# A change to a kernel

A Trainium2 kernel in Tile. Each change is traced through the code before it is run; then its result is given, and at the end why.

## The kernel

This version passes the check below.

~~~python
from contextlib import ExitStack
import concourse.bass as bass
import concourse.tile as tile
from concourse import mybir
from concourse.masks import make_identity
from concourse._compat import with_exitstack
F32 = mybir.dt.float32
F16 = mybir.dt.float16
F8 = mybir.dt.float8e5
AF = mybir.ActivationFunctionType
ALU = mybir.AluOpType
C = 96
NS = 16
NJ = 3
T = 512
NK = T // 128
NBC = 2
HID = 384
RANK = 6
@with_exitstack
def tile_mamba_linear_attention_ffn(
    ctx: ExitStack,
    tc: tile.TileContext,
    x: bass.AP,
    in_proj_w: bass.AP,
    conv_w: bass.AP,
    conv_b: bass.AP,
    x_proj_w: bass.AP,
    dt_proj_w: bass.AP,
    dt_proj_b: bass.AP,
    A_log: bass.AP,
    D: bass.AP,
    out_proj_w: bass.AP,
    ln_gamma: bass.AP,
    ln_beta: bass.AP,
    Wqkv: bass.AP,
    bqkv: bass.AP,
    Wff: bass.AP,
    bff: bass.AP,
    W1: bass.AP,
    b1: bass.AP,
    W2: bass.AP,
    b2: bass.AP,
    out: bass.AP,
):
    nc = tc.nc
    B, _, L = x.shape
    NP = B // 2
    NCH = L // T
    PSUM = bass.MemoryType.PSUM
    const = ctx.enter_context(tc.tile_pool(name="const", bufs=1))
    p1 = ctx.enter_context(tc.tile_pool(name="p1", bufs=1))
    p2 = ctx.enter_context(tc.tile_pool(name="p2", bufs=2))
    pl = ctx.enter_context(tc.tile_pool(name="pl", bufs=NCH + 1))
    dram = ctx.enter_context(tc.tile_pool(name="dram", bufs=3, space=bass.MemoryType.DRAM))
    ps_a = ctx.enter_context(tc.tile_pool(name="ps_a", bufs=2, space=PSUM))
    ps_c = ctx.enter_context(tc.tile_pool(name="ps_c", bufs=1, space=PSUM))
    ps_y = ctx.enter_context(tc.tile_pool(name="ps_y", bufs=1, space=PSUM))
    ps_m = ctx.enter_context(tc.tile_pool(name="ps_m", bufs=2, space=PSUM))
    def psum():
        return ps_m.tile([128, T], F32, tag="m", name="pm")
    x_tiles = {}
    def load_x(p, c):
        t = pl.tile([C, 2, T], F32, tag="x", name="xt")
        nc.sync.dma_start(
            t, x[2 * p : 2 * p + 2, :, c * T : (c + 1) * T].rearrange("b c t -> c b t")
        )
        x_tiles[p, c] = t
    for c in range(NCH):
        load_x(0, c)
    ident = const.tile([128, 128], F32, name="ident")
    make_identity(nc, ident)
    mhalf = const.tile([128, 8], F32, name="mhalf")
    nc.vector.memset(mhalf, -0.5)
    def blocks(name, size, n, value):
        t = const.tile([C, n, size], F32, name=name)
        nc.vector.memset(t, value)
        nc.gpsimd.affine_select(
            out=t, in_=t, pattern=[[-size, n], [0, size]], compare_op=ALU.is_ge,
            fill=0.0, base=0, channel_multiplier=1,
        )
        nc.gpsimd.affine_select(
            out=t, in_=t, pattern=[[size, n], [0, size]], compare_op=ALU.is_ge,
            fill=0.0, base=size - 1, channel_multiplier=-1,
        )
        return t.rearrange("p n s -> p (n s)")
    groups = blocks("groups", 3, 32, 1.0)
    heads = blocks("heads", 16, 6, 0.25)
    sel = const.tile([C, NS, 2, 64], F32, name="sel")
    nc.vector.memset(sel, 1.0)
    nc.gpsimd.affine_select(
        out=sel, in_=sel, pattern=[[-1, NS], [-16, 2], [0, 64]], compare_op=ALU.is_equal,
        fill=0.0, base=-64, channel_multiplier=1,
    )
    ones_row = const.tile([128, 2], F32, name="ones_row")
    nc.vector.memset(ones_row, 1.0)
    gamma = const.tile([128, C], F32, name="gamma")
    beta = const.tile([128, C], F32, name="beta")
    nc.sync.dma_start(gamma, ln_gamma.unsqueeze(0).to_broadcast([128, C]))
    nc.sync.dma_start(beta, ln_beta.unsqueeze(0).to_broadcast([128, C]))
    cb = const.tile([128, NJ], F32, name="cb")
    dtb = const.tile([128, NJ], F32, name="dtb")
    dvec = const.tile([128, NJ], F32, name="dvec")
    aneg = const.tile([128, NJ, NS], F32, name="aneg")
    b1q = const.tile([128, 3], F32, name="b1q")
    b2q = const.tile([C, 1], F32, name="b2q")
    cw = const.tile([C, 2, 4], F32, name="cw")
    with nc.allow_non_contiguous_dma(reason="small per-channel vectors"):
        for h in range(2):
            rows = slice(64 * h, 64 * h + 64)
            nc.scalar.dma_start(cb[rows], conv_b.rearrange("(j p) -> p j", p=64))
            nc.scalar.dma_start(dtb[rows], dt_proj_b.rearrange("(j p) -> p j", p=64))
            nc.scalar.dma_start(dvec[rows], D.rearrange("(j p) -> p j", p=64))
            nc.scalar.dma_start(aneg[rows], A_log.rearrange("(j p) n -> p j n", p=64))
        nc.scalar.dma_start(b1q, b1.rearrange("(m p) -> p m", p=128))
        nc.scalar.dma_start(b2q, b2.unsqueeze(1))
        nc.scalar.dma_start(cw, conv_w.rearrange("(g p) o k -> p g (o k)", p=C))
    nc.scalar.activation(aneg, aneg, AF.Exp)
    nc.vector.tensor_scalar_mul(aneg, aneg, -1.0)
    wk = const.tile([C, 4, 2 * C], F32, name="wk")
    wz = const.tile([C, 2 * C], F32, name="wz")
    xpT = const.tile([128, NJ, C], F32, name="xpT")
    dtT = const.tile([2 * RANK, NJ, 128], F32, name="dtT")
    woT = const.tile([128, NJ, C], F32, name="woT")
    dd = const.tile([128, NJ, 128], F32, name="dd")
    wqkv = const.tile([C + 1, 3 * C], F32, name="wqkv")
    wqT = const.tile([C, C + 1], F32, name="wqT")
    wff = const.tile([C, C], F32, name="wff")
    bffr = const.tile([C + 1, C], F32, name="bffr")
    w1T = const.tile([C, HID], F8, name="w1T")
    w2T = const.tile([128, 3, C], F8, name="w2T")
    nc.sync.dma_start(wqkv[0:C], Wqkv)
    nc.sync.dma_start(wqkv[C : C + 1], bqkv.unsqueeze(0))
    nc.sync.dma_start(wff, Wff)
    nc.sync.dma_start(bffr[C : C + 1], bff.unsqueeze(0))
    with tc.tile_pool(name="prep", bufs=2) as prep:
        wn = prep.tile([C, 4, C], F32, tag="w", name="wn")
        nc.sync.dma_start(wn, in_proj_w.rearrange("(g p) c -> p g c", p=C))
        for k in range(4):
            ps = psum()
            for g in range(2):
                ws = prep.tile([C, C], F32, tag="ws", name="ws")
                nc.vector.tensor_scalar_mul(ws, wn[:, g, :], cw[:, g, k : k + 1])
                nc.tensor.transpose(ps[0:C, g * C : (g + 1) * C], ws, ident[0:C, 0:C])
            nc.vector.tensor_copy(wk[:, k, :], ps[0:C, 0 : 2 * C])
        ps = psum()
        for g in range(2):
            nc.tensor.transpose(ps[0:C, g * C : (g + 1) * C], wn[:, 2 + g, :], ident[0:C, 0:C])
        nc.vector.tensor_copy(wz, ps[0:C, 0 : 2 * C])
        xn = prep.tile([C, NJ, 128], F32, tag="w", name="xn")
        nc.vector.memset(xn, 0.0)
        dn = prep.tile([128, NJ, 2 * RANK], F32, tag="dn", name="dn", bufs=1)
        nc.vector.memset(dn, 0.0)
        xsrc = x_proj_w.rearrange("r (j e) -> r j e", e=64)
        with nc.allow_non_contiguous_dma(reason="small weights"):
            for h in range(2):
                cols = slice(64 * h, 64 * h + 64)
                for to, of, n in ((0, 0, RANK), (32, RANK, NS), (64, RANK + NS, NS)):
                    nc.sync.dma_start(
                        xn[to + n * h : to + n * h + n, :, cols], xsrc[of : of + n]
                    )
                nc.scalar.dma_start(
                    dn[cols, :, RANK * h : RANK * h + RANK],
                    dt_proj_w.rearrange("(j p) r -> p j r", p=64),
                )
        for j in range(NJ):
            ps = psum()
            nc.tensor.transpose(ps[:, 0:C], xn[:, j, :], ident[0:C, 0:C])
            nc.tensor.transpose(ps[0 : 2 * RANK, C : C + 128], dn[:, j, :], ident)
            nc.vector.tensor_copy(xpT[:, j, :], ps[:, 0:C])
            nc.vector.tensor_copy(dtT[:, j, :], ps[0 : 2 * RANK, C : C + 128])
            nc.vector.tensor_scalar_mul(dd[:, j, :], ident, dvec[:, j : j + 1])
        on = prep.tile([C, NJ, 2, 64], F32, tag="w", name="on")
        for h in range(2):
            nc.sync.dma_start(on[:, :, h, :], out_proj_w.rearrange("c (j e) -> c j e", e=64))
        ps = psum()
        for j in range(NJ):
            nc.tensor.transpose(
                ps[:, j * C : (j + 1) * C], on[:, j].rearrange("p h e -> p (h e)"),
                ident[0:C, 0:C],
            )
        nc.vector.tensor_copy(woT.rearrange("p j c -> p (j c)"), ps[:, 0 : NJ * C])
        ps = psum()
        nc.tensor.transpose(ps[0:C, 0 : C + 1], wqkv[:, 0:C], ident[0 : C + 1, 0 : C + 1])
        nc.vector.tensor_copy(wqT, ps[0:C, 0 : C + 1])
        w1n = prep.tile([128, 3, C], F32, tag="w", name="w1n")
        nc.sync.dma_start(w1n, W1.rearrange("(m p) c -> p m c", p=128))
        ps = psum()
        for m in range(3):
            nc.tensor.transpose(ps[0:C, m * 128 : (m + 1) * 128], w1n[:, m, :], ident)
        nc.vector.tensor_copy(w1T, ps[0:C, 0:HID], saturate=False)
        w2n = prep.tile([C, HID], F32, tag="w", name="w2n")
        nc.sync.dma_start(w2n, W2)
        ps = psum()
        for m in range(3):
            nc.tensor.transpose(
                ps[:, m * C : (m + 1) * C], w2n[:, m * 128 : (m + 1) * 128], ident[0:C, 0:C]
            )
        nc.vector.tensor_copy(
            w2T.rearrange("p m c -> p (m c)"), ps[:, 0 : 3 * C], saturate=False
        )
        b8 = prep.tile([128, 4], F8, tag="b8", name="b8", bufs=1)
        nc.vector.tensor_copy(b8[:, 0:3], b1q, saturate=False)
        nc.vector.tensor_copy(b8[0:C, 3:4], b2q, saturate=False)
        nc.vector.tensor_copy(b1q, b8[:, 0:3])
        nc.vector.tensor_copy(b2q, b8[0:C, 3:4])
    t1e = const.tile([128, 2 * NK, C + 1], F32, name="t1e")
    t1p = [const.tile([128, NK, C + 1], F32, name=f"t1p{i}") for i in range(2)]
    nc.vector.memset(t1e[:, :, C : C + 1], 1.0)
    for t in t1p:
        nc.vector.memset(t[:, :, C : C + 1], 1.0)
    def rsqrt(out_, var, eps, n):
        nc.gpsimd.tensor_scalar_add(out_, var, eps)
        nc.gpsimd.tensor_tensor(out_, out_, mhalf[0 : out_.shape[0], 0:n], op=ALU.pow)
    def norm_stats(src, n, eps, rstd, nmr, st_tag):
        mv = p2.tile([128, n, 2], F32, tag=f"mv{st_tag}", name="mv")
        for i in range(n):
            st = p2.tile([128, 6], F32, tag=f"st{st_tag}", name="st", bufs=4)
            nc.vector.bn_stats(st, src[:, i, :])
            nc.vector.bn_aggr(mv[:, i, :], st)
        rsqrt(rstd, mv[:, :, 1], eps, n)
        nc.vector.scalar_tensor_tensor(nmr, mv[:, :, 0], -1.0, rstd, ALU.mult, ALU.mult)
    def normalise(dst, src, i, rstd, nmr, q):
        nc.scalar.activation(
            dst, src, AF.Identity, bias=nmr[:, q : q + 1], scale=rstd[:, q : q + 1]
        )
    gn = {}
    def gn_begin(p):
        gn[p] = {"st": p2.tile([C, 2, NCH, 6], F32, tag="gnst", name="gnst")}
    def gn_chunk(p, c):
        for b in range(2):
            nc.vector.bn_stats(gn[p]["st"][:, b, c, :], x_tiles[p, c][:, b, :])
    def gn_end(p):
        g = gn[p]
        mv = p2.tile([C, 2, 2], F32, tag="gnmv", name="gnmv")
        for b in range(2):
            nc.vector.bn_aggr(mv[:, b, :], g["st"][:, b].rearrange("p c s -> p (c s)"))
        mean = p2.tile([C, 2], F32, tag="gnmean", name="gnmean")
        rstd = p2.tile([C, 2], F32, tag="gnrstd", name="gnrstd")
        dev = p2.tile([C, 2], F32, tag="gndev", name="gndev")
        m0 = p2.tile([C, 2], F32, tag="gnm0", name="gnm0")
        nc.vector.tensor_copy(m0, mv[:, :, 0])
        ps = psum()
        nc.tensor.matmul(ps[0:C, 0:2], lhsT=groups, rhs=m0, start=True, stop=True)
        nc.vector.tensor_scalar_mul(mean, ps[0:C, 0:2], 1.0 / 3.0)
        nc.vector.tensor_sub(dev, m0, mean)
        nc.vector.tensor_mul(dev, dev, dev)
        nc.vector.tensor_add(dev, dev, mv[:, :, 1])
        ps = psum()
        nc.tensor.matmul(ps[0:C, 0:2], lhsT=groups, rhs=dev, start=True, stop=True)
        nc.vector.tensor_scalar_mul(dev, ps[0:C, 0:2], 1.0 / 3.0)
        rsqrt(rstd, dev, 1e-5, 2)
        g["mean"], g["rstd"] = mean, rstd
    halo = {}
    def prologue(p, c, s):
        g = gn[p]
        u = p1.tile([C, 2, T + 3], F32, tag="u", name="u")
        if c == 0:
            nc.vector.memset(u[:, :, 0:3], 0.0)
        else:
            nc.vector.tensor_copy(u[:, :, 0:3], halo[0])
        for b in range(2):
            nc.vector.tensor_scalar(
                u[:, b, 3 : T + 3], x_tiles[p, c][:, b, :], g["mean"][:, b : b + 1],
                g["rstd"][:, b : b + 1], ALU.subtract, ALU.mult,
            )
        halo[0] = p2.tile([C, 2, 3], F32, tag="halo", name="halo")
        nc.vector.tensor_copy(halo[0], u[:, :, T : T + 3])
        yield
        xm = s["xm"] = p1.tile([128, NJ, T], F32, tag="xm", name="xm")
        zs = s["zs"] = p2.tile([128, NJ, T], F32, tag="zs", name="zs")
        for j in range(NJ):
            ps = psum()
            for b in range(2):
                for k in range(4):
                    nc.tensor.matmul(
                        ps[64 * b : 64 * b + 64, :], lhsT=wk[:, k, 64 * j : 64 * j + 64],
                        rhs=u[:, b, k : k + T], start=(k == 0), stop=(k == 3),
                    )
            nc.scalar.activation(xm[:, j, :], ps, AF.Silu, bias=cb[:, j : j + 1])
            yield
        for j in range(NJ):
            ps = psum()
            for b in range(2):
                nc.tensor.matmul(
                    ps[64 * b : 64 * b + 64, :], lhsT=wz[:, 64 * j : 64 * j + 64],
                    rhs=u[:, b, 3 : T + 3], start=True, stop=True,
                )
            nc.scalar.activation(zs[:, j, :], ps, AF.Silu)
        yield
        dbl = s["dbl"] = p2.tile([C, T], F32, tag="dbl", name="dbl")
        ps = psum()
        for j in range(NJ):
            nc.tensor.matmul(
                ps[0:C, :], lhsT=xpT[:, j, :], rhs=xm[:, j, :],
                start=(j == 0), stop=(j == NJ - 1),
            )
        nc.scalar.copy(dbl, ps[0:C, :])
        bd = s["bd"] = dram.tile([2 * NS, T], F32, tag="bd", name="bd")
        nc.sync.dma_start(bd, dbl[32:64, :])
        yield
        delta = s["delta"] = p2.tile([128, NJ, T], F32, tag="delta", name="delta")
        du = s["du"] = p2.tile([128, NJ, T], F32, tag="du", name="du")
        ya = p1.tile([128, NJ, T], F32, tag="ya", name="ya")
        for j in range(NJ):
            ps = psum()
            nc.tensor.matmul(
                ps, lhsT=dtT[:, j, :], rhs=dbl[0 : 2 * RANK, :], start=True, stop=True
            )
            nc.scalar.activation(ya[:, j, :], ps, AF.Abs, bias=dtb[:, j : j + 1])
            nc.vector.tensor_scalar(
                delta[:, j, :], ps, dtb[:, j : j + 1], 0.0, ALU.add, ALU.max
            )
        yield
        nc.scalar.activation(ya, ya, AF.Exp, scale=-1.0)
        nc.scalar.activation(du, ya, AF.Ln, bias=1.0)
        yield
        nc.gpsimd.tensor_add(delta, delta, ya)
        nc.vector.tensor_scalar(ya, ya, 1.0, -1.0, ALU.add, ALU.add)
        nc.gpsimd.tensor_sub(du, du, ya)
        yield
        nc.gpsimd.tensor_add(delta, delta, du)
        nc.gpsimd.tensor_mul(du, delta, xm)
        yield
    state = {}
    def scan(p, c, s, fill):
        ys = [ps_y.tile([128, T], F32, tag=f"y{j}", name=f"y{j}") for j in range(NJ)]
        for j in range(NJ):
            nc.tensor.matmul(ys[j], lhsT=dd[:, j, :], rhs=s["xm"][:, j, :], start=True, stop=False)
        last = state.get(0)
        new = p2.tile([128, NS, NJ], F32, tag="state", name="state")
        for n in range(NS):
            if n % NBC == 0:
                bb = p2.tile([128, NBC, T], F32, tag="bb", name="bb", bufs=3)
                for h in range(2):
                    nc.sync.dma_start(
                        bb[64 * h : 64 * h + 64],
                        s["bd"][NS * h + n : NS * h + n + NBC, :]
                        .unsqueeze(0)
                        .to_broadcast([64, NBC, T]),
                    )
            cc = ps_c.tile([128, T], F32, tag="cc", name="cc")
            nc.tensor.matmul(
                cc, lhsT=sel[64:C, n].rearrange("p h e -> p (h e)"), rhs=s["dbl"][64:C, :],
                start=True, stop=True,
            )
            dbu = p2.tile([128, NJ, T], F32, tag="dbu", name="dbu")
            nc.gpsimd.tensor_mul(
                dbu, s["du"], bb[:, n % NBC, :].unsqueeze(1).to_broadcast([128, NJ, T])
            )
            hs = p2.tile([128, NJ, T], F32, tag="hs", name="hs")
            for j in range(NJ):
                da = ps_a.tile([128, T], F32, tag="da", name="da")
                nc.scalar.activation(da, s["delta"][:, j, :], AF.Exp, scale=aneg[:, j, n : n + 1])
                nc.vector.tensor_tensor_scan(
                    hs[:, j, :], da, dbu[:, j, :],
                    last[:, n, j : j + 1] if c else 0.0, ALU.mult, ALU.add,
                )
            nc.scalar.copy(new[:, n, :], hs[:, :, T - 1])
            nc.vector.tensor_mul(dbu, hs, cc.unsqueeze(1).to_broadcast([128, NJ, T]))
            for j in range(NJ):
                nc.tensor.matmul(
                    ys[j], lhsT=ident, rhs=dbu[:, j, :], start=False, stop=(n == NS - 1)
                )
            fill(n)
        state[0] = new
        for j in range(NJ):
            nc.vector.tensor_mul(s["zs"][:, j, :], ys[j], s["zs"][:, j, :])
    kept = {}
    gram = {}
    def epilogue(p, c, s):
        zs = s["zs"]
        o = t1e[:, :, 0:C]
        for b in range(2):
            rows = slice(64 * b, 64 * b + 64)
            ps = psum()
            for k in range(NK):
                for j in range(NJ):
                    nc.tensor.matmul(
                        ps[:, k * C : (k + 1) * C], lhsT=zs[rows, j, k * 128 : (k + 1) * 128],
                        rhs=woT[rows, j, :], start=(j == 0), stop=(j == NJ - 1),
                    )
            nc.scalar.copy(
                o[:, b * NK : (b + 1) * NK, :],
                ps[:, 0 : NK * C].rearrange("p (k c) -> p k c", c=C),
            )
            yield
        rs = p2.tile([128, 2 * NK], F32, tag="rs0", name="rs0")
        nm = p2.tile([128, 2 * NK], F32, tag="nm0", name="nm0")
        norm_stats(o, 2 * NK, 1e-5, rs, nm, 0)
        yield
        for i in range(2 * NK):
            normalise(o[:, i, :], o[:, i, :], i, rs, nm, i)
        nc.gpsimd.tensor_mul(o, o, gamma.unsqueeze(1).to_broadcast([128, 2 * NK, C]))
        nc.gpsimd.tensor_add(o, o, beta.unsqueeze(1).to_broadcast([128, 2 * NK, C]))
        yield
        x1 = pl.tile([128, 2 * NK, C], F32, tag="x1", name="x1")
        for b in range(2):
            ps = psum()
            for k in range(NK):
                nc.tensor.transpose(
                    ps[:, k * C : (k + 1) * C], x_tiles[p, c][:, b, k * 128 : (k + 1) * 128],
                    ident[0:C, 0:C],
                )
            nc.vector.tensor_add(
                x1[:, b * NK : (b + 1) * NK, :],
                ps[:, 0 : NK * C].rearrange("p (k c) -> p k c", c=C),
                o[:, b * NK : (b + 1) * NK, :],
            )
        yield
        rs = pl.tile([128, 2 * NK], F32, tag="rs1", name="rs1")
        nm = pl.tile([128, 2 * NK], F32, tag="nm1", name="nm1")
        norm_stats(x1, 2 * NK, 1e-5, rs, nm, 1)
        kept[p, c] = (x1, rs, nm)
        yield
        for i in range(2 * NK):
            normalise(t1e[:, i, 0:C], x1[:, i, :], i, rs, nm, i)
        if c == 0:
            gram[p] = p2.tile([C + 1, 2, C + 1], F32, tag="gram", name="gram")
        for b in range(2):
            ps = psum()
            for k in range(NK):
                t = t1e[:, b * NK + k, :]
                nc.tensor.matmul(
                    ps[0 : C + 1, 0 : C + 1], lhsT=t, rhs=t, start=(k == 0), stop=(k == NK - 1)
                )
            if c == 0:
                nc.vector.tensor_copy(gram[p][:, b, :], ps[0 : C + 1, 0 : C + 1])
            else:
                nc.vector.tensor_add(gram[p][:, b, :], ps[0 : C + 1, 0 : C + 1], gram[p][:, b, :])
        yield
    attn_w = {}
    def attention_weights(p):
        w = attn_w[p] = p2.tile([C + 1, 2, C], F32, tag="attw", name="attw")
        for b in range(2):
            ps = psum()
            nc.tensor.matmul(
                ps[0 : C + 1, 0:C], lhsT=gram[p][:, b, :], rhs=wqkv[:, C : 2 * C],
                start=True, stop=True,
            )
            gk = p2.tile([C + 1, C], F32, tag="gk", name="gk")
            nc.vector.tensor_copy(gk, ps[0 : C + 1, 0:C])
            ps = psum()
            nc.tensor.matmul(
                ps[0:C, 0:C], lhsT=wqkv[:, 2 * C : 3 * C], rhs=gk, start=True, stop=True
            )
            kv = p2.tile([C, C], F32, tag="kv", name="kv")
            nc.vector.tensor_mul(kv, ps[0:C, 0:C], heads)
            ps = psum()
            nc.tensor.matmul(ps[0:C, 0:C], lhsT=kv, rhs=wff, start=True, stop=True)
            kf = p2.tile([C, C], F32, tag="kf", name="kf")
            nc.vector.tensor_copy(kf, ps[0:C, 0:C])
            ps = psum()
            nc.tensor.matmul(ps[0 : C + 1, 0:C], lhsT=wqT, rhs=kf, start=True, stop=True)
            nc.vector.tensor_copy(w[0:C, b, :], ps[0:C, 0:C])
            nc.vector.tensor_add(
                w[C : C + 1, b, :], ps[C : C + 1, 0:C], bffr[C : C + 1, :]
            )
            yield
    def finish(p, c):
        x1, rs1, nm1 = kept.pop((p, c))
        for b in range(2):
            blk = slice(b * NK, (b + 1) * NK)
            tp = t1p[b]
            for k in range(NK):
                normalise(tp[:, k, 0:C], x1[:, b * NK + k, :], k, rs1, nm1, b * NK + k)
            ps = psum()
            for k in range(NK):
                nc.tensor.transpose(ps[0 : C + 1, k * 128 : (k + 1) * 128], tp[:, k, :], ident)
            tT = p2.tile([C + 1, T], F32, tag="rows", name="tT")
            nc.scalar.copy(tT, ps[0 : C + 1, :])
            yield
            ps = psum()
            for k in range(NK):
                nc.tensor.matmul(
                    ps[:, k * C : (k + 1) * C], lhsT=tT[:, k * 128 : (k + 1) * 128],
                    rhs=attn_w[p][:, b, :], start=True, stop=True,
                )
            x1f = x1[:, blk, :].rearrange("p k c -> p (k c)")
            nc.vector.tensor_add(x1f, ps[:, 0 : NK * C], x1f)
            yield
            rs = p2.tile([128, NK], F32, tag="rs2", name="rs2")
            nm = p2.tile([128, NK], F32, tag="nm2", name="nm2")
            norm_stats(x1[:, blk, :], NK, 1e-5, rs, nm, 2)
            o2 = p1.tile([128, NK, C], F32, tag="o2", name="o2")
            for k in range(NK):
                normalise(o2[:, k, :], x1[:, b * NK + k, :], k, rs, nm, k)
            yield
            ps = psum()
            for k in range(NK):
                nc.tensor.transpose(ps[0:C, k * 128 : (k + 1) * 128], o2[:, k, :], ident)
            qT = p2.tile([C, T], F8, tag="qT", name="qT")
            nc.scalar.activation(qT, ps[0:C, :], AF.Copy, saturate=False)
            h8 = p1.tile([128, 3, T], F8, tag="h8", name="h8")
            for m in range(3):
                ps = psum()
                nc.tensor.matmul(
                    ps, lhsT=w1T[:, m * 128 : (m + 1) * 128], rhs=qT, start=True, stop=True
                )
                h16 = p2.tile([128, T], F16, tag="h16", name="h16")
                nc.scalar.copy(h16, ps)
                nc.vector.tensor_scalar(h16, h16, b1q[:, m : m + 1], 0.0, ALU.add, ALU.max)
                nc.gpsimd.tensor_copy(h8[:, m, :], h16, saturate=False)
            yield
            ps = psum()
            for m in range(3):
                nc.tensor.matmul(
                    ps[0:C, :], lhsT=w2T[:, m, :], rhs=h8[:, m, :], start=(m == 0), stop=(m == 2)
                )
            y16 = p1.tile([C, T], F16, tag="y16", name="y16")
            nc.scalar.copy(y16, ps[0:C, :])
            nc.vector.tensor_scalar(y16, y16, b2q, None, ALU.add)
            ps = psum()
            for k in range(NK):
                nc.tensor.transpose(
                    ps[0:C, k * 128 : (k + 1) * 128], x1[:, b * NK + k, :], ident
                )
            res = p2.tile([C, T], F32, tag="rows", name="res")
            nc.vector.tensor_add(res, ps[0:C, :], y16)
            nc.sync.dma_start(out[2 * p + b, :, c * T : (c + 1) * T], res)
            yield
    chunks = [(p, c) for p in range(NP) for c in range(NCH)]
    slots = {i: {} for i in range(len(chunks))}
    gn_begin(0)
    for c in range(NCH):
        gn_chunk(0, c)
    gn_end(0)
    for _ in prologue(0, 0, slots[0]):
        pass
    def beside(i):
        p, c = chunks[i]
        if i > 0:
            yield from epilogue(*chunks[i - 1], slots[i - 1])
            del slots[i - 1]
        if p + 1 < NP:
            if c == 0:
                gn_begin(p + 1)
            load_x(p + 1, c)
            gn_chunk(p + 1, c)
            if c == NCH - 1:
                gn_end(p + 1)
            yield
        if i + 1 < len(chunks):
            yield from prologue(*chunks[i + 1], slots[i + 1])
        if p > 0:
            if c == 0:
                yield from attention_weights(p - 1)
            yield from finish(p - 1, c)
    for i, (p, c) in enumerate(chunks):
        work = beside(i)
        def fill(n):
            for _ in range(2):
                next(work, None)
        scan(p, c, slots[i], fill)
        for _ in work:
            pass
    for _ in epilogue(*chunks[-1], slots[len(chunks) - 1]):
        pass
    for _ in attention_weights(NP - 1):
        pass
    for c in range(NCH):
        for _ in finish(NP - 1, c):
            pass
_INS = [
    "x",
    "L0_conv_in_proj_w",
    "L0_conv_conv_w",
    "L0_conv_conv_b",
    "L0_conv_x_proj_w",
    "L0_conv_dt_proj_w",
    "L0_conv_dt_proj_b",
    "L0_conv_A_log",
    "L0_conv_D",
    "L0_conv_out_proj_w",
    "L0_conv_ln_gamma",
    "L0_conv_ln_beta",
    "L1_attn_Wqkv",
    "L1_attn_bqkv",
    "L1_attn_Wff",
    "L1_attn_bff",
    "L1_ffn_W1",
    "L1_ffn_b1",
    "L1_ffn_W2",
    "L1_ffn_b2",
]
def kernel(**inputs):
    import numpy as _np
    import concourse.bacc as _bacc
    import concourse.tile as _tile
    from concourse import mybir as _mybir
    from concourse.bass_utils import run_bass_kernel_spmd as _run
    nc = _bacc.Bacc("TRN2", target_bir_lowering=False, num_devices=1)
    shape = inputs["x"].shape
    flat = (shape[0], shape[1], shape[2] * shape[3])
    arrays, args = {}, []
    for name in _INS:
        a = _np.ascontiguousarray(inputs[name])
        if name == "x":
            a = a.reshape(flat)
        arrays[f"in_{name}_dram"] = a
        args.append(
            nc.dram_tensor(
                f"in_{name}_dram", a.shape, _mybir.dt.from_np(a.dtype), kind="ExternalInput"
            ).ap()
        )
    args.append(nc.dram_tensor("out_0_dram", flat, _mybir.dt.float32, kind="ExternalOutput").ap())
    with _tile.TileContext(nc) as tc:
        tile_mamba_linear_attention_ffn(tc, *args)
    r = _run(nc, [arrays], core_ids=[0])
    return r.results[0]["out_0_dram"].reshape(shape)
~~~

## The check

Each version is built for the chip and then run in the instruction-level simulator with its race detector on. The run must end, and the outputs must be finite and agree with the reference within bounds. A version can fail by a data race, a semaphore race, a deadlock, NaN or inf, wrong values, a read of memory that it has not written, or a refusal by the build. The simulator fills memory that was never written with NaN and refuses most reads of bytes that still belong to an earlier tile. Tile gives a tile its slot at its first write; tiles of one tag take their slots in the order in which the code first writes them, while other ready work may be reordered; a deadlock over slots is found when the kernel is built. The race detector takes semaphore waits and drains, with what follows from them, as order. Queue order serves between TensorE's matmuls and transposes, except in the row-tile case below; on another engine it does not order a compute instruction's write after an earlier compute instruction's read, whatever the distance. It also counts as data races, when nothing orders them, two engines on one PSUM bank and 32-partition quadrant, reads included; two matmuls from different row tiles of one tiling mode into one bank and quadrant; and two Pool instructions in which different Q7 cores both read or both write the same 16 partitions, the cores being counted from each operand's start partition. A wait on an engine's compute instruction covers its earlier compute instructions. Most reads of SBUF or PSUM bytes last written under another tensor's name are refused, padding included.

## Change 1, to the kernel above

~~~diff
--- before.py
+++ after.py
@@ -59,15 +59,14 @@
     ps_m = ctx.enter_context(tc.tile_pool(name="ps_m", bufs=2, space=PSUM))
     def psum():
         return ps_m.tile([128, T], F32, tag="m", name="pm")
-    x_tiles = {}
-    def load_x(p, c):
-        t = pl.tile([C, 2, T], F32, tag="x", name="xt")
+    def load_x(p, c, tag, bufs):
+        t = p2.tile([C, 2, T], F32, tag=tag, name=tag, bufs=bufs)
         nc.sync.dma_start(
             t, x[2 * p : 2 * p + 2, :, c * T : (c + 1) * T].rearrange("b c t -> c b t")
         )
-        x_tiles[p, c] = t
-    for c in range(NCH):
-        load_x(0, c)
+        return t
+    xg = {(0, c): load_x(0, c, "xg", 2) for c in range(2)}
+    x_tiles = {(0, 0): load_x(0, 0, "x", 3)}
     ident = const.tile([128, 128], F32, name="ident")
     make_identity(nc, ident)
     mhalf = const.tile([128, 8], F32, name="mhalf")
@@ -133,77 +132,76 @@
     nc.sync.dma_start(wqkv[C : C + 1], bqkv.unsqueeze(0))
     nc.sync.dma_start(wff, Wff)
     nc.sync.dma_start(bffr[C : C + 1], bff.unsqueeze(0))
-    with tc.tile_pool(name="prep", bufs=2) as prep:
-        wn = prep.tile([C, 4, C], F32, tag="w", name="wn")
-        nc.sync.dma_start(wn, in_proj_w.rearrange("(g p) c -> p g c", p=C))
-        for k in range(4):
-            ps = psum()
-            for g in range(2):
-                ws = prep.tile([C, C], F32, tag="ws", name="ws")
-                nc.vector.tensor_scalar_mul(ws, wn[:, g, :], cw[:, g, k : k + 1])
-                nc.tensor.transpose(ps[0:C, g * C : (g + 1) * C], ws, ident[0:C, 0:C])
-            nc.vector.tensor_copy(wk[:, k, :], ps[0:C, 0 : 2 * C])
+    wn = p2.tile([C, 4, C], F32, tag="hs", name="wn")
+    nc.sync.dma_start(wn, in_proj_w.rearrange("(g p) c -> p g c", p=C))
+    for k in range(4):
         ps = psum()
         for g in range(2):
-            nc.tensor.transpose(ps[0:C, g * C : (g + 1) * C], wn[:, 2 + g, :], ident[0:C, 0:C])
-        nc.vector.tensor_copy(wz, ps[0:C, 0 : 2 * C])
-        xn = prep.tile([C, NJ, 128], F32, tag="w", name="xn")
-        nc.vector.memset(xn, 0.0)
-        dn = prep.tile([128, NJ, 2 * RANK], F32, tag="dn", name="dn", bufs=1)
-        nc.vector.memset(dn, 0.0)
-        xsrc = x_proj_w.rearrange("r (j e) -> r j e", e=64)
-        with nc.allow_non_contiguous_dma(reason="small weights"):
-            for h in range(2):
-                cols = slice(64 * h, 64 * h + 64)
-                for to, of, n in ((0, 0, RANK), (32, RANK, NS), (64, RANK + NS, NS)):
-                    nc.sync.dma_start(
-                        xn[to + n * h : to + n * h + n, :, cols], xsrc[of : of + n]
-                    )
-                nc.scalar.dma_start(
-                    dn[cols, :, RANK * h : RANK * h + RANK],
-                    dt_proj_w.rearrange("(j p) r -> p j r", p=64),
-                )
-        for j in range(NJ):
-            ps = psum()
-            nc.tensor.transpose(ps[:, 0:C], xn[:, j, :], ident[0:C, 0:C])
-            nc.tensor.transpose(ps[0 : 2 * RANK, C : C + 128], dn[:, j, :], ident)
-            nc.vector.tensor_copy(xpT[:, j, :], ps[:, 0:C])
-            nc.vector.tensor_copy(dtT[:, j, :], ps[0 : 2 * RANK, C : C + 128])
-            nc.vector.tensor_scalar_mul(dd[:, j, :], ident, dvec[:, j : j + 1])
-        on = prep.tile([C, NJ, 2, 64], F32, tag="w", name="on")
+            ws = p2.tile([C, C], F32, tag="pr", name="ws")
+            nc.vector.tensor_scalar_mul(ws, wn[:, g, :], cw[:, g, k : k + 1])
+            nc.tensor.transpose(ps[0:C, g * C : (g + 1) * C], ws, ident[0:C, 0:C])
+        nc.vector.tensor_copy(wk[:, k, :], ps[0:C, 0 : 2 * C])
+    ps = psum()
+    for g in range(2):
+        nc.tensor.transpose(ps[0:C, g * C : (g + 1) * C], wn[:, 2 + g, :], ident[0:C, 0:C])
+    nc.vector.tensor_copy(wz, ps[0:C, 0 : 2 * C])
+    xn = p2.tile([C, NJ, 128], F32, tag="hs", name="xn")
+    nc.vector.memset(xn, 0.0)
+    dn = p2.tile([128, NJ, 2 * RANK], F32, tag="dbu", name="dn", bufs=3)
+    nc.vector.memset(dn, 0.0)
+    xsrc = x_proj_w.rearrange("r (j e) -> r j e", e=64)
+    with nc.allow_non_contiguous_dma(reason="small weights"):
         for h in range(2):
-            nc.sync.dma_start(on[:, :, h, :], out_proj_w.rearrange("c (j e) -> c j e", e=64))
+            cols = slice(64 * h, 64 * h + 64)
+            for to, of, n in ((0, 0, RANK), (32, RANK, NS), (64, RANK + NS, NS)):
+                nc.sync.dma_start(
+                    xn[to + n * h : to + n * h + n, :, cols], xsrc[of : of + n]
+                )
+            nc.scalar.dma_start(
+                dn[cols, :, RANK * h : RANK * h + RANK],
+                dt_proj_w.rearrange("(j p) r -> p j r", p=64),
+            )
+    for j in range(NJ):
         ps = psum()
-        for j in range(NJ):
-            nc.tensor.transpose(
-                ps[:, j * C : (j + 1) * C], on[:, j].rearrange("p h e -> p (h e)"),
-                ident[0:C, 0:C],
-            )
-        nc.vector.tensor_copy(woT.rearrange("p j c -> p (j c)"), ps[:, 0 : NJ * C])
-        ps = psum()
-        nc.tensor.transpose(ps[0:C, 0 : C + 1], wqkv[:, 0:C], ident[0 : C + 1, 0 : C + 1])
-        nc.vector.tensor_copy(wqT, ps[0:C, 0 : C + 1])
-        w1n = prep.tile([128, 3, C], F32, tag="w", name="w1n")
-        nc.sync.dma_start(w1n, W1.rearrange("(m p) c -> p m c", p=128))
-        ps = psum()
-        for m in range(3):
-            nc.tensor.transpose(ps[0:C, m * 128 : (m + 1) * 128], w1n[:, m, :], ident)
-        nc.vector.tensor_copy(w1T, ps[0:C, 0:HID], saturate=False)
-        w2n = prep.tile([C, HID], F32, tag="w", name="w2n")
-        nc.sync.dma_start(w2n, W2)
-        ps = psum()
-        for m in range(3):
-            nc.tensor.transpose(
-                ps[:, m * C : (m + 1) * C], w2n[:, m * 128 : (m + 1) * 128], ident[0:C, 0:C]
-            )
-        nc.vector.tensor_copy(
-            w2T.rearrange("p m c -> p (m c)"), ps[:, 0 : 3 * C], saturate=False
-        )
-        b8 = prep.tile([128, 4], F8, tag="b8", name="b8", bufs=1)
-        nc.vector.tensor_copy(b8[:, 0:3], b1q, saturate=False)
-        nc.vector.tensor_copy(b8[0:C, 3:4], b2q, saturate=False)
-        nc.vector.tensor_copy(b1q, b8[:, 0:3])
-        nc.vector.tensor_copy(b2q, b8[0:C, 3:4])
+        nc.tensor.transpose(ps[:, 0:C], xn[:, j, :], ident[0:C, 0:C])
+        nc.tensor.transpose(ps[0 : 2 * RANK, C : C + 128], dn[:, j, :], ident)
+        nc.vector.tensor_copy(xpT[:, j, :], ps[:, 0:C])
+        nc.vector.tensor_copy(dtT[:, j, :], ps[0 : 2 * RANK, C : C + 128])
+        nc.vector.tensor_scalar_mul(dd[:, j, :], ident, dvec[:, j : j + 1])
+    on = p2.tile([C, NJ, 2, 64], F32, tag="hs", name="on")
+    for h in range(2):
+        nc.sync.dma_start(on[:, :, h, :], out_proj_w.rearrange("c (j e) -> c j e", e=64))
+    ps = psum()
+    for j in range(NJ):
+        nc.tensor.transpose(
+            ps[:, j * C : (j + 1) * C], on[:, j].rearrange("p h e -> p (h e)"),
+            ident[0:C, 0:C],
+        )
+    nc.vector.tensor_copy(woT.rearrange("p j c -> p (j c)"), ps[:, 0 : NJ * C])
+    ps = psum()
+    nc.tensor.transpose(ps[0:C, 0 : C + 1], wqkv[:, 0:C], ident[0 : C + 1, 0 : C + 1])
+    nc.vector.tensor_copy(wqT, ps[0:C, 0 : C + 1])
+    w1n = p2.tile([128, 3, C], F32, tag="hs", name="w1n")
+    nc.sync.dma_start(w1n, W1.rearrange("(m p) c -> p m c", p=128))
+    ps = psum()
+    for m in range(3):
+        nc.tensor.transpose(ps[0:C, m * 128 : (m + 1) * 128], w1n[:, m, :], ident)
+    nc.vector.tensor_copy(w1T, ps[0:C, 0:HID], saturate=False)
+    w2n = p2.tile([C, HID], F32, tag="hs", name="w2n")
+    nc.sync.dma_start(w2n, W2)
+    ps = psum()
+    for m in range(3):
+        nc.tensor.transpose(
+            ps[:, m * C : (m + 1) * C], w2n[:, m * 128 : (m + 1) * 128], ident[0:C, 0:C]
+        )
+    nc.vector.tensor_copy(
+        w2T.rearrange("p m c -> p (m c)"), ps[:, 0 : 3 * C], saturate=False
+    )
+    b8 = p2.tile([128, 4], F8, tag="qT", name="b8")
+    nc.vector.tensor_copy(b8[:, 0:3], b1q, saturate=False)
+    nc.vector.tensor_copy(b8[0:C, 3:4], b2q, saturate=False)
+    nc.vector.tensor_copy(b1q, b8[:, 0:3])
+    nc.vector.tensor_copy(b2q, b8[0:C, 3:4])
     t1e = const.tile([128, 2 * NK, C + 1], F32, name="t1e")
     t1p = [const.tile([128, NK, C + 1], F32, name=f"t1p{i}") for i in range(2)]
     nc.vector.memset(t1e[:, :, C : C + 1], 1.0)
@@ -228,8 +226,9 @@
     def gn_begin(p):
         gn[p] = {"st": p2.tile([C, 2, NCH, 6], F32, tag="gnst", name="gnst")}
     def gn_chunk(p, c):
-        for b in range(2):
-            nc.vector.bn_stats(gn[p]["st"][:, b, c, :], x_tiles[p, c][:, b, :])
+        t = xg.pop((p, c))
+        for b in range(2):
+            nc.vector.bn_stats(gn[p]["st"][:, b, c, :], t[:, b, :])
     def gn_end(p):
         g = gn[p]
         mv = p2.tile([C, 2, 2], F32, tag="gnmv", name="gnmv")
@@ -254,6 +253,8 @@
     halo = {}
     def prologue(p, c, s):
         g = gn[p]
+        if (p, c) not in x_tiles:
+            x_tiles[p, c] = load_x(p, c, "x", 3)
         u = p1.tile([C, 2, T + 3], F32, tag="u", name="u")
         if c == 0:
             nc.vector.memset(u[:, :, 0:3], 0.0)
@@ -323,49 +324,84 @@
         nc.gpsimd.tensor_mul(du, delta, xm)
         yield
     state = {}
-    def scan(p, c, s, fill):
-        ys = [ps_y.tile([128, T], F32, tag=f"y{j}", name=f"y{j}") for j in range(NJ)]
-        for j in range(NJ):
-            nc.tensor.matmul(ys[j], lhsT=dd[:, j, :], rhs=s["xm"][:, j, :], start=True, stop=False)
+    ahead = {}
+    gate = []
+    def decay(s, i):
+        n, j = divmod(i, NJ)
+        da = ps_a.tile([128, T], F32, tag="da", name="da")
+        nc.scalar.activation(da, s["delta"][:, j, :], AF.Exp, scale=aneg[:, j, n : n + 1])
+        return da
+    def rows_b(s, n):
+        if n % NBC == 0:
+            bb = s["bb"] = p2.tile([128, NBC, T], F32, tag="bb", name="bb", bufs=3)
+            for h in range(2):
+                nc.sync.dma_start(
+                    bb[64 * h : 64 * h + 64],
+                    s["bd"][NS * h + n : NS * h + n + NBC, :]
+                    .unsqueeze(0)
+                    .to_broadcast([64, NBC, T]),
+                )
+        dbu = p2.tile([128, NJ, T], F32, tag="dbu", name="dbu", bufs=3)
+        nc.gpsimd.tensor_mul(
+            dbu, s["du"], s["bb"][:, n % NBC, :].unsqueeze(1).to_broadcast([128, NJ, T])
+        )
+        return dbu
+    def rows_c(s, n):
+        cc = ps_c.tile([128, T], F32, tag="cc", name="cc")
+        nc.tensor.matmul(
+            cc, lhsT=sel[64:C, n].rearrange("p h e -> p (h e)"), rhs=s["dbl"][64:C, :],
+            start=True, stop=True,
+        )
+        return cc
+    def start_scan(s):
+        ahead["da"] = [decay(s, i) for i in range(2)]
+        ahead["dbu"] = [rows_b(s, n) for n in range(2)]
+    def scan(p, c, s, nxt, fill):
         last = state.get(0)
         new = p2.tile([128, NS, NJ], F32, tag="state", name="state")
+        ys = None
         for n in range(NS):
-            if n % NBC == 0:
-                bb = p2.tile([128, NBC, T], F32, tag="bb", name="bb", bufs=3)
-                for h in range(2):
-                    nc.sync.dma_start(
-                        bb[64 * h : 64 * h + 64],
-                        s["bd"][NS * h + n : NS * h + n + NBC, :]
-                        .unsqueeze(0)
-                        .to_broadcast([64, NBC, T]),
+            hs = p2.tile([128, NJ, T], F32, tag="hs", name="hs")
+            dbu = ahead["dbu"].pop(0)
+            for j in range(NJ):
+                nc.vector.tensor_tensor_scan(
+                    hs[:, j, :], ahead["da"].pop(0), dbu[:, j, :],
+                    last[:, n, j : j + 1] if c else 0.0, ALU.mult, ALU.add,
+                )
+                i = n * NJ + j + 2
+                if i < NS * NJ:
+                    ahead["da"].append(decay(s, i))
+                elif nxt is not None:
+                    ahead["da"].append(decay(nxt, i - NS * NJ))
+            if n + 2 < NS:
+                ahead["dbu"].append(rows_b(s, n + 2))
+            elif nxt is not None:
+                ahead["dbu"].append(rows_b(nxt, n + 2 - NS))
+            if n == 0:
+                cc = rows_c(s, 0)
+                for g in gate:
+                    g()
+                gate.clear()
+                ys = [ps_y.tile([128, T], F32, tag=f"y{j}", name=f"y{j}") for j in range(NJ)]
+                for j in range(NJ):
+                    nc.tensor.matmul(
+                        ys[j], lhsT=dd[:, j, :], rhs=s["xm"][:, j, :], start=True, stop=False
                     )
-            cc = ps_c.tile([128, T], F32, tag="cc", name="cc")
-            nc.tensor.matmul(
-                cc, lhsT=sel[64:C, n].rearrange("p h e -> p (h e)"), rhs=s["dbl"][64:C, :],
-                start=True, stop=True,
-            )
-            dbu = p2.tile([128, NJ, T], F32, tag="dbu", name="dbu")
-            nc.gpsimd.tensor_mul(
-                dbu, s["du"], bb[:, n % NBC, :].unsqueeze(1).to_broadcast([128, NJ, T])
-            )
-            hs = p2.tile([128, NJ, T], F32, tag="hs", name="hs")
-            for j in range(NJ):
-                da = ps_a.tile([128, T], F32, tag="da", name="da")
-                nc.scalar.activation(da, s["delta"][:, j, :], AF.Exp, scale=aneg[:, j, n : n + 1])
-                nc.vector.tensor_tensor_scan(
-                    hs[:, j, :], da, dbu[:, j, :],
-                    last[:, n, j : j + 1] if c else 0.0, ALU.mult, ALU.add,
-                )
+            pr = p2.tile([128, NJ, T], F32, tag="pr", name="pr")
+            nc.vector.tensor_mul(pr, hs, cc.unsqueeze(1).to_broadcast([128, NJ, T]))
+            if n + 1 < NS:
+                cc = rows_c(s, n + 1)
             nc.scalar.copy(new[:, n, :], hs[:, :, T - 1])
-            nc.vector.tensor_mul(dbu, hs, cc.unsqueeze(1).to_broadcast([128, NJ, T]))
             for j in range(NJ):
                 nc.tensor.matmul(
-                    ys[j], lhsT=ident, rhs=dbu[:, j, :], start=False, stop=(n == NS - 1)
+                    ys[j], lhsT=ident, rhs=pr[:, j, :], start=False, stop=(n == NS - 1)
                 )
             fill(n)
         state[0] = new
-        for j in range(NJ):
-            nc.vector.tensor_mul(s["zs"][:, j, :], ys[j], s["zs"][:, j, :])
+        def close():
+            for j in range(NJ):
+                nc.vector.tensor_mul(s["zs"][:, j, :], ys[j], s["zs"][:, j, :])
+        gate.append(close)
     kept = {}
     gram = {}
     def epilogue(p, c, s):
@@ -524,36 +560,45 @@
     gn_begin(0)
     for c in range(NCH):
         gn_chunk(0, c)
+        if c + 2 < NCH:
+            xg[0, c + 2] = load_x(0, c + 2, "xg", 2)
     gn_end(0)
     for _ in prologue(0, 0, slots[0]):
         pass
     def beside(i):
         p, c = chunks[i]
+        if p + 1 < NP:
+            if c == 0:
+                gn_begin(p + 1)
+                xg[p + 1, 0] = load_x(p + 1, 0, "xg", 2)
+            if c + 1 < NCH:
+                xg[p + 1, c + 1] = load_x(p + 1, c + 1, "xg", 2)
+            gn_chunk(p + 1, c)
+            if c == NCH - 1:
+                gn_end(p + 1)
+            yield
+        if i + 1 < len(chunks):
+            yield from prologue(*chunks[i + 1], slots[i + 1])
         if i > 0:
             yield from epilogue(*chunks[i - 1], slots[i - 1])
             del slots[i - 1]
-        if p + 1 < NP:
-            if c == 0:
-                gn_begin(p + 1)
-            load_x(p + 1, c)
-            gn_chunk(p + 1, c)
-            if c == NCH - 1:
-                gn_end(p + 1)
-            yield
-        if i + 1 < len(chunks):
-            yield from prologue(*chunks[i + 1], slots[i + 1])
         if p > 0:
             if c == 0:
                 yield from attention_weights(p - 1)
             yield from finish(p - 1, c)
+    start_scan(slots[0])
     for i, (p, c) in enumerate(chunks):
         work = beside(i)
         def fill(n):
-            for _ in range(2):
-                next(work, None)
-        scan(p, c, slots[i], fill)
-        for _ in work:
-            pass
+            if n < NS - 1:
+                for _ in range(2 if n else 1):
+                    next(work, None)
+            else:
+                for _ in work:
+                    pass
+        scan(p, c, slots[i], slots.get(i + 1), fill)
+    for g in gate:
+        g()
     for _ in epilogue(*chunks[-1], slots[len(chunks) - 1]):
         pass
     for _ in attention_weights(NP - 1):
~~~

### Trace

1. Hunks, in the diff's order.
- `load_x` allocates from `p2` with a given tag. `xg` (2 slots) feeds the statistics and `x` (3 slots) feeds prologue and epilogue. The `NCH + 1` slots of `pl` tag `x` go.
- The `prep` pool goes. `wn`, `xn`, `on`, `w1n`, `w2n` use tag `hs`, `ws` uses `pr`, `dn` uses `dbu` (bufs 3), `b8` uses `qT`.
- `gn_chunk` pops from `xg`. `prologue` loads `x` itself.
- `scan` is rewritten: `decay` two tiles ahead (`da`), `rows_b` two ahead (`dbu`), `rows_c` one ahead (`cc`), product in the new `pr`, `ys` opened at n = 0 after `gate`, and `close` deferred to the next scan.
- `beside(i)` now runs group statistics, then `prologue(i+1)`, then `epilogue(i-1)`, then attention and finish. `fill` takes one step at n = 0, two up to n = 14, and drains the rest at n = 15.

2. Space. The shape is not printed, so the total depends on NCH. At NCH = 8, in bytes per partition: const about 29152; p1 4128 + 2·6144 + 2·1536 + 1024 = 20512. For p2, seven tags of 12288 (zs, delta, du, bb, hs, pr, x) give 86016. Adding dbu 18432, xg 8192, dbl 4096, rows 4096, qT 1024, h16 2048 and about 7936 of small tags gives 131840. pl takes 9·(3072 + 64) = 28224. The sum is 209728, against about 208 KiB usable by the Trainium skill's SBUF page. It fits, with about 3 KiB to spare. A smaller NCH needs less.

3. Setup tiles in `hs`. The order is wn, xn, on, w1n, w2n, then the scan's hs. `on` takes wn's slot after the `wz` transposes of `wn[:, 2 + g, :]`, which are written earlier in the code. `w1n` follows xn's last transpose. Every reuse comes after the last use in code order. `ws` in `pr` has two slots, each read at once by one transpose. `dn` is read before `start_scan` fills the `dbu` slots. This closes.

4. Tag `xg`. Loads (0,0) and (0,1) fill two slots, and (0,2) comes after `gn_chunk(0, 0)`. In `beside` at c = 0, tiles (p+1,0) and (p+1,1) are loaded and 0 is consumed. At c = 1, tile 2 is loaded while 1 is live. At the last c nothing is loaded. No more than two are ever live, and each key exists when popped.

5. Tag `x`, three slots. `prologue(i+1)` loads x(i+1) while x(i) and x(i-1) wait for their epilogues. Three tiles are live. x(i+2) follows `epilogue(i-1)`, which `beside(i)` completes. This is exactly enough, and it shows the new liveness: an object read in `epilogue(i-1)` now outlives the start of `prologue(i+1)`.

6. Scan tags. `da`: two ahead, each popped and read by the scan before the next `decay`. `dbu`: three slots, with n, n+1 live and n+2 the third. `bb`: at n even, `rows_b(n+2)` opens a new one while the earlier pair has been read; three slots suffice. `cc`: one slot, reused only after the `pr` multiply. At n = 14 `rows_b(nxt, 0)` needs `nxt["du"]`. By then fills 0 to 13 have given 1 + 26 = 27 steps, and statistics plus prologue take about a dozen, so du and delta have been written in the code. `pr` alternates two slots, each released by its three matmuls.

7. `ys` and `gate`. At n = 0 of scan i, `close` of i-1 reads the old `ys` and writes zs(i-1) before the new y0 to y2 are written. `xm` has one slot: the `dd` matmuls of scan i stand before `fill(0)`, so xm(i+1) comes after its last read. For delta, du and dbl, (i+1) and (i) are live, and (i-1) ended with scan i-1. Two slots are enough for these.

8. Does the same hold for zs? The unchanged line `zs = s["zs"] = p2.tile([128, NJ, T], F32, tag="zs", name="zs")` has two slots. zs(i-1) is read in `epilogue(i-1)` as `lhsT=zs[rows, j, k * 128 : (k + 1) * 128]`. In the old order that epilogue preceded `prologue(i+1)`, which kept two live. The new order puts `yield from prologue(*chunks[i + 1], slots[i + 1])` first.
- i = 0: zs(0) is slot 0, and zs(1), written in `beside(0)`, is slot 1.
- i = 1: scan 1 runs `close` on zs(0), and then `prologue(2)` first-writes zs(2). Both slots are held: zs(1) for scans and epilogue still to come, zs(0) for `epilogue(0)`, which is later in the code.
So the write of zs(2) must wait for the matmuls of `epilogue(0)`.

9. Could those matmuls be moved ahead, since other ready work may be reordered? They write `ps = psum()`, tag `m`, two slots, first-written in code order. In `prologue(2)` the z loop has three tiles: j = 0 and j = 1 take both slots, and their only reader is `nc.scalar.activation(zs[:, j, :], ps, AF.Silu)`, which waits for zs(2)'s slot. The first activation cannot run, so the j = 0 bank stays held. The xm banks before it are released by their own Silu. The j = 2 tile cannot get a slot, and then neither can the later dbl, delta and epilogue `m` tiles. `epilogue(0)` can therefore never write its first PSUM tile, so zs(0) is never released. The cycle is zs(2) → release of zs(0) → epilogue matmul → an `m` slot → Silu into zs(2). No schedule escapes, because the order within a tag is fixed.

10. Does it need three chunks? Yes. The `NCH` slots, the carried state and `if c + 2 < NCH` all point to more than two chunks. With exactly two it would not arise, but the printed lines do not give the shape.

11. Remaining places. `x1` is still made in the epilogue before `finish`, within NCH + 1 slots. Attention of p-1 at c = 0 follows `epilogue(i-1)`, which completes `gram[p-1]`. Pool work is elementwise from start 0. `decay` writes PSUM as fp32 on ScalarE. No second fault appears.

12. Weighing. The slot cycle on `zs`, closed through the two `m` banks, is certain on every schedule once a third chunk exists, and it is met while the kernel is built, before any value is computed. The forecast is a deadlock over slots found at build.

Verdict before the run: it deadlocks (chance of passing: 4 in 100).

### Result

The version deadlocked.

~~~text
DeadlockException: Deadlock detected!
Tile x_1461 (needed by I-1462, InstDMACopy from kernel.py::64) is waiting for a slot of tag 'x' (without tag= or offset=, a tile's tag is its name) of pool 'p2' (bufs=3); all of that tag's slots are held by x_449, x_85, x_889.
Tile u_1463 (needed by I-1464, InstTensorCopy from kernel.py::262) is waiting for a slot of tag 'u' (without tag= or offset=, a tile's tag is its name) of pool 'p1' (bufs=1); all of that tag's slots are held by u_891.
Tile gnmv_15968 (needed by I-15969, InstBNStatsAggregate from kernel.py::236) is waiting for a slot of tag 'gnmv' (without tag= or offset=, a tile's tag is its name) of pool 'p2' (bufs=2); all of that tag's slots are held by gnmv_10050, gnmv_4294.
Tile zs_898 (needed by I-975, InstActivation from kernel.py::290) is waiting for a slot of tag 'zs' (without tag= or offset=, a tile's tag is its name) of pool 'p2' (bufs=2); all of that tag's slots are held by zs_306, zs_458.
Tile pm_980 (needed by I-981, InstMatmult from kernel.py::286) is waiting for a slot of tag 'm' of pool 'ps_m' (bufs=2); all of that tag's slots are held by pm_972, pm_976.
If the tiles on a line above must be live at the same time, raise bufs= for their tag or give some of them another tag.
  line 652, in kernel: with _tile.TileContext(nc) as tc:
~~~

## Trying a fix

Steps 8 and 9 found this. zs_898 is zs(2), held out by zs_306 and zs_458; pm_980 is the third z-loop tile, behind pm_972 and pm_976. The x_1461, u_1463 and gnmv_15968 lines follow. Only the epilogue's zs-reading steps must precede the next prologue.

~~~diff
--- before.py
+++ after.py
@@ -578,8 +578,13 @@
                 gn_end(p + 1)
             yield
+        if i > 0:
+            tail = epilogue(*chunks[i - 1], slots[i - 1])
+            for _ in range(2):
+                next(tail)
+                yield
         if i + 1 < len(chunks):
             yield from prologue(*chunks[i + 1], slots[i + 1])
         if i > 0:
-            yield from epilogue(*chunks[i - 1], slots[i - 1])
+            yield from tail
             del slots[i - 1]
         if p > 0:
~~~

The first two epilogue steps hold every read of zs(i-1), so its slot is free before zs(i+1) is written. The close at n = 0 precedes them. No space is added. Statistics, these two steps and ten prologue steps make 13, within the 27 taken before rows_b(nxt, 0). t1e keeps its order, and x still has three live tiles. The tight SBUF total and a fault hidden behind the deadlock are the remaining risks. Chance of passing: 88 in 100.

The patched version passed the check.

The run confirms that running two epilogue steps first removes the deadlock, and that the space and the lines behind it pass; the patched version was not run on a chip. The patch cures the fault. It gives up part of the new order: both output projections precede the next prologue again. In the forecast, "hold every read of zs(i-1)" is too wide: `close` also reads `s["zs"]`, at n = 0. "Must precede the next prologue" is too strict: it is enough that these steps stand before the z loop of that prologue, where zs(i+1) is first written. No other place needs mending.

## Why change 1 failed

The rule comes from the check's text: tiles of one tag are first written in code order, and a tile waits until a slot is free. Before the change, `beside` ran the whole previous epilogue ahead of the next prologue. Two zs tiles were then live at most, and two slots were enough.

On a chip. The build stops while the instructions are being ordered, so no program exists and nothing reaches a chip.

The trace in hindsight. Steps 8 and 9 decided it, and they hold: zs is live across three chunks, and the cycle closes through the two `m` banks. Recounted, the space sum of 209728 bytes for NCH = 8, the 27 fill steps before n = 14 against 11 for statistics and prologue, and the three live `x` tiles all hold. The message settles the doubt of step 10 about a third chunk, since it names four `x` tiles. Step 2 rested on an assumed NCH. The other closures of steps 3 to 7 and 11 are supported by the patched version, which keeps those lines and passed.

To carry over. When a change reorders software-pipelined stages, recount for every unchanged tag how many tiles are live between first write and last read. Then check whether the late reader itself needs a slot, such as a shared PSUM tag, that the waiting writer's inputs hold.
